# A change to a kernel

A Trainium2 kernel in raw Bass. Each change is traced through the code before it is run; then its result is given, and at the end why.

## The inputs

The reference program's inputs, by name, type and shape:

~~~text
L0_attn_x: float32 [16, 256, 128]
L0_attn_W_el: float32 [128, 24]
L0_attn_b_el: float32 [24]
L0_attn_W_le: float32 [24, 128]
L0_attn_b_le: float32 [128]
L0_ffn_router_w: float32 [64, 128]
L0_ffn_e_bias: float32 [64]
L0_ffn_Wg: float32 [64, 128, 64]
L0_ffn_Wu: float32 [64, 128, 64]
L0_ffn_Wd: float32 [64, 64, 128]
L0_ffn_SWg: float32 [128, 128]
L0_ffn_SWu: float32 [128, 128]
L0_ffn_SWd: float32 [128, 128]
~~~

## The kernel

This version passes the check below. Parts that the changes do not touch are left out, as marked.

~~~python
from contextlib import ExitStack
import concourse.bass as bass
from concourse import mybir
ALU = mybir.AluOpType
ACT = mybir.ActivationFunctionType
AX = mybir.AxisListType
F32 = mybir.dt.float32
F32R = mybir.dt.float32r
BF16 = mybir.dt.bfloat16
I32 = mybir.dt.int32
P = 128
D = 128
CODE = 24
CHECK = 12
NE = 64
NG = 8
GE = NE // NG
TOPG = 4
DI = 64
PAIR = 2
NPAIR = NE // PAIR
SCALE = 2.5
LN_EPS = 1e-5
FD_EPS = 1e-10
SCALES = (2, 4, 8, 16, 32)
BIG = 3.0e38
SIG_HALF = 2.0 ** -24
C_IDENT = 0
C_DFT = 128
C_HB = 256
C_WB = 384
C_TRI = 512
C_IOTA = 576
C_KA = 640
C_KA2 = 641
C_EIDX = 642
C_ONE = 643
C_LX = 644
NCONST = 652
def recurrent_block_kernel(nc, x, const, w_el, wle_pad, bel_col, router_t, e_bias, wgu, wd, shared, out):
    T = x.shape[0]
    NT = T // P
    NCH = 4
    CT = NT // NCH
    QT = NT // 4
    BLK = 512
    TB = BLK // P
    NB = T // BLK
    HALF = T // 2
    HB = HALF // BLK
    ND = 2 * HB
    x_rows = x.rearrange("(p j) e -> p (j e)", j=NT)
    out_rows = out.rearrange("(p j) e -> p (j e)", j=NT)
    coef_dram = nc.dram_tensor("coef_by_expert", [NE, T], F32).ap()
    with ExitStack() as ctx:
        def sb(name, shape, dt=F32):
            return ctx.enter_context(nc.sbuf_tensor(name, shape, dt))
        def sem(name):
            return ctx.enter_context(nc.semaphore(name))
        gu_ps = ctx.enter_context(nc.psum_tensor("gu_ps", [P, 4, BLK], F32))
        y_ps = ctx.enter_context(nc.psum_tensor("y_ps", [P, 4, BLK], F32))
        x_sb = sb("x_sb", [P, NT * D])
        cst = sb("cst", [P, NCONST])
# ... lines 64 to 73 left out
        xh = sb("xh", [P, T], F32R)
        xl = sb("xl", [P, T], F32R)
# ... lines 76 to 83 left out
        dim = sb("dim", [1, 4])
# ... lines 85 to 100 left out
        s_sb = sb("s_sb", [P, NT * D])
# ... lines 102 to 121 left out
        used = sb("used", [P, NCH, NE])
# ... lines 123 to 127 left out
        act_c = sb("act_c", [NE, 1])
        rk = sb("rk", [NE, 6])
        place = sb("place", [NE, NE])
        order = sb("order", [1, NE + 2 * PAIR], I32)
        nact = sb("nact", [1, 1], I32)
        WP = 3 * D
# ... lines 134 to 139 left out
        cb = [sb(f"cb{b}", [P, HALF]) for b in range(2)]
        ones = sb("ones", [P, BLK])
        sg = [sb(f"sg{b}", [P, BLK]) for b in range(2)]
        mt = [sb(f"mt{b}", [P, BLK]) for b in range(2)]
        ht = [sb(f"ht{b}", [P, BLK]) for b in range(2)]
        hh = [sb(f"hh{b}", [P, BLK], F32R) for b in range(2)]
        hl = [sb(f"hl{b}", [P, BLK], F32R) for b in range(2)]
        res = xn[:, 0:HALF]
        gt = xn[:, HALF:T].rearrange("p (b n) -> p b n", n=BLK)
        ident = cst[:, C_IDENT:C_IDENT + P]
# ... lines 150 to 193 left out
        s_ready = sem("s_ready")
        coef_ready = sem("coef_ready")
        coeft_ps_ready = sem("coeft_ps_ready")
        coeft_ready = sem("coeft_ready")
        coeft_out = [sem(f"coeft_out{c}") for c in range(NCH)]
        used_ready = sem("used_ready")
        used_ps_ready = sem("used_ps_ready")
        active_ready = sem("active_ready")
        rank_ps_ready = sem("rank_ps_ready")
        place_ready = sem("place_ready")
        order_ps_ready = sem("order_ps_ready")
        order_ready = sem("order_ready")
        sw_h_ready = sem("sw_h_ready")
        sw_l_ready = sem("sw_l_ready")
        H = []
# ... lines 209 to 211 left out
                "m_ready", "h_ready", "hh_ready", "hl_ready", "down_done", "gt_ready", "gback_ready",
                "gs_ready", "res_ready", "res_out")})
        block = ctx.enter_context(nc.Block())
        def tile(buf, j):
            return buf[:, j * D:(j + 1) * D]
        def blocks_of(h, b):
            return slice(h * HALF + b * BLK, h * HALF + (b + 1) * BLK)
        def pairs(n_active):
            return (n_active + 1) // 2
        @block.sync
        def _(sp):
            sp.dma_start(cst[:, :], const).then_inc(cst_in, 16)
            w = CT * D
            for c in range(NCH):
                sp.dma_start(x_sb[:, c * w:(c + 1) * w], x_rows[:, c * w:(c + 1) * w]).then_inc(x_in[c], 16)
            for dst, src in ((rt_sb, router_t), (wel_sb, w_el), (wle_sb, wle_pad), (bel_sb, bel_col), (sraw, shared)):
                sp.dma_start(dst[:, :], src).then_inc(small_in, 16)
            sp.dma_start(eb_sb[:, :], e_bias.to_broadcast([P, NE])).then_inc(small_in, 16)
            by_tile = coef_dram.rearrange("e (c t a p) -> e c t a p", c=NCH, a=2, p=P)
            for c in range(NCH):
                sp.wait_ge(coeft_ready, c + 1)
                for a in range(2):
                    sp.dma_start(by_tile[:, c, :, a, :],
                                 coef_t[a * NE:(a + 1) * NE, c, :].rearrange("e (t p) -> e t p", p=P)
                                 ).then_inc(coeft_out[c], 16)
            for c in range(NCH):
                sp.wait_ge(coeft_out[c], 32)
            sp.wait_ge(order_ready, 3)
            n_pairs = pairs(sp.value_load(nact[0:1, 0:1], min_val=1, max_val=NE))
            def experts(k):
                return [sp.value_load(order[0:1, bass.ds(PAIR * (k - 1) + m, 1)], min_val=0, max_val=NE - 1)
                        for m in range(PAIR)]
            gate_up = raw[:, 0:2 * D].rearrange("p (what m i) -> p m what i", what=2, m=PAIR)
            def load_weights(h, chosen):
                s = H[h]
                for m, e in enumerate(chosen):
                    pick = bass.ds(e, 1)
                    sp.dma_start(gate_up[:, m], wgu[pick].rearrange("a h w i -> (a h) w i")).then_inc(s["raw_in"], 16)
                    sp.dma_start(raw[m * DI:(m + 1) * DI, 2 * D:3 * D],
                                 wd[pick].rearrange("a i h -> (a i) h")).then_inc(s["raw_in"], 16)
            def load_coefs(h, chosen, b):
                for m, e in enumerate(chosen):
                    sp.dma_start(cb[b][m * DI:(m + 1) * DI, :],
                                 coef_dram[bass.ds(e, 1), h * HALF:(h + 1) * HALF].to_broadcast([DI, HALF])
                                 ).then_inc(H[h][f"cb_in{b}"], 16)
            for h in range(2):
                s = H[h]
                chosen = experts(1)
                if h == 1:
                    o = H[0]
                    sp.wait_ge(o["w_l_ready"], n_pairs + 1)
                load_weights(h, chosen)
                if h == 1:
                    sp.wait_ge(o["h_ready"], (n_pairs + 1) * HB)
                    sp.wait_ge(o["cb_in0"], (n_pairs + 2) // 2 * 32)
                    sp.wait_ge(o["cb_in1"], (n_pairs + 1) // 2 * 32)
                load_coefs(h, chosen, 0)
                def load_next(k, b):
                    chosen = experts(k + 1)
                    sp.wait_ge(s["w_l_ready"], k)
                    load_weights(h, chosen)
                    sp.wait_ge(s["h_ready"], k * HB)
                    load_coefs(h, chosen, b)
                load_next(1, 1)
                with sp.Fori(0, NPAIR // 2) as i:
                    for b in range(2):
                        k = i * 2 + (b + 2)
                        with sp.If(k <= n_pairs):
                            load_next(k, b)
                for g in range(HB):
                    sp.wait_ge(s["res_ready"], g + 1)
                    at = slice((h * HALF // BLK + g) * BLK, (h * HALF // BLK + g + 1) * BLK)
                    sp.dma_start(out_rows[:, at], res[:, g * BLK:(g + 1) * BLK]).then_inc(s["res_out"], 16)
            for h in range(2):
                sp.wait_ge(H[h]["res_out"], 16 * HB)
        @block.tensor
        def _(pe):
            def mm3(out_ap, lhs, rhs, start=True):
                (lh, ll), (rh, rl) = lhs, rhs
                pe.matmul(out_ap, ll, rh, start=start, stop=False, skip_group_check=True)
                pe.matmul(out_ap, lh, rl, start=False, stop=False, skip_group_check=True)
                return pe.matmul(out_ap, lh, rh, start=False, stop=True, skip_group_check=True)
            pe.wait_ge(cst_in, 16)
            def transposes(g):
                pe.wait_ge(xn_ready, g // 2 + 1)
                if g >= 4:
                    pe.wait_ge(xl_ready, g - 3)
                for t in range(TB):
                    last = pe.transpose(gu_ps[:, g % 4, t * P:(t + 1) * P], tile(xn, g * TB + t), ident)
                last.then_inc(xt_ready, 1)
            def logits(g):
                pe.wait_ge(xl_ready, g + 1)
                if g == 0:
                    pe.wait_ge(rt_l_ready, 1)
                for t in range(TB):
                    j = g * TB + t
                    at = j % CT * NE
                    last = mm3(y_ps[:, j // CT, at:at + NE], (tile(xh, j), tile(xl, j)), (rt_h[:, :], rt_l[:, :]))
                last.then_inc(logit_ready, 1)
# ... lines 311 to 315 left out
            misc = gu_ps[:, 3, :]
            pe.wait_ge(xl_ready, NB)
            pe.wait_ge(dim_ready, 1)
            pe.matmul(misc[:, 0:1], cst[0:1, C_ONE:C_ONE + 1].to_broadcast([1, P]), dim[0:1, 3:4], start=True, stop=True).then_inc(dimb_ready, 1)
            pe.wait_ge(dftf_ready, 1)
            pe.matmul(misc[:, 128:256], dft_f[:, :], dft, start=True, stop=True).then_inc(circ_ps_ready, 1)
            pe.wait_ge(circ_ready, 1)
            pe.matmul(misc[:, 256:256 + CODE], circ[:, :], wel_sb[:, :], start=True, stop=True).then_inc(cel_ps_ready, 1)
            pe.wait_ge(cel_l_ready, 1)
            for c in range(2):
# ... lines 326 to 333 left out
            for c in range(2):
                pe.wait_ge(bits_ready, c + 1)
                pe.matmul(gu_ps[:, 2 + c, :], hb_bf[:, :], bits[:, c * BLK:(c + 1) * BLK],
                          start=True, stop=True).then_inc(syn_ps_ready, 1)
            for c in range(2):
                pe.wait_ge(syn_ready, c + 1)
                pe.matmul(gu_ps[:, c, :], wb_bf[:, :], syn[:, c * BLK:(c + 1) * BLK],
                          start=True, stop=True).then_inc(wt_ps_ready, 1)
            pe.wait_ge(circ_l_ready, 1)
            pe.wait_ge(wle_l_ready, 1)
            pe.wait_ge(corr_ready, 2)
            for g in range(NB):
                if g >= 4:
                    pe.wait_ge(s_ready, g - 3)
                for t in range(TB):
                    j = g * TB + t
# ... lines 350 to 361 left out
                    last = pe.transpose(y_ps[:, c, t * P:(t + 1) * P],
                                        coef[:, c % 2, 2 * t:2 * t + 2, :].rearrange("p t e -> p (t e)"), ident)
                last.then_inc(coeft_ps_ready, 1)
            pe.wait_ge(s_ready, NB)
            pe.wait_ge(used_ready, 1)
            for c in range(NCH):
                last = pe.matmul(misc[0:NE, 0:1], used[:, c, :], cst[:, C_ONE:C_ONE + 1], start=(c == 0),
                                 stop=(c == NCH - 1))
            last.then_inc(used_ps_ready, 1)
            pe.wait_ge(active_ready, 1)
            pe.matmul(misc[0:NE, 8:9], cst[0:NE, C_TRI:C_TRI + NE], act_c[:, :], start=True, stop=True)
            pe.matmul(misc[0:NE, 9:10], cst[0:NE, C_ONE:C_ONE + 1].to_broadcast([NE, NE]), act_c[:, :],
                      start=True, stop=True).then_inc(rank_ps_ready, 1)
            pe.wait_ge(place_ready, 1)
            pe.matmul(misc[0:1, 64:64 + NE], cst[0:NE, C_EIDX:C_EIDX + 1], place[:, :],
                      start=True, stop=True).then_inc(order_ps_ready, 1)
            pe.wait_ge(order_ready, 3)
            pe.wait_ge(coeft_ready, NCH)
            pe.wait_ge(sw_l_ready, 1)
            n_pairs = pairs(pe.value_load(nact[0:1, 0:1], min_val=1, max_val=NE))
            S = (sw_h, sw_l)
            W = [(w_h[b], w_l[b]) for b in range(2)]
            def down(h, n, b, w, first):
                s = H[h]
                pe.wait_ge(s["hl_ready"], n + 1)
                wh, wl = (v[:, 2 * D:3 * D] for v in w)
                mm3(y_ps[:, b, :], (wh, wl), (hh[b % 2][:, :], hl[b % 2][:, :]),
                    start=first).then_inc(s["down_done"], 1)
            def pair(h, k, w, before):
                s = H[h]
                for b in range(HB):
                    n = k * HB + b
                    if not isinstance(n, int) or n >= 2:
                        pe.wait_ge(s["m_ready"], n - 1)
                    at = blocks_of(h, b)
                    for what, name in ((0, "g_ready"), (1, "u_ready")):
                        wh, wl = (v[:, what * D:(what + 1) * D] for v in w)
                        mm3(gu_ps[:, 2 * (b % 2) + what, :], (wh, wl), (xh[:, at], xl[:, at])).then_inc(s[name], 1)
                    if b >= 2:
                        down(h, n - 2, b - 2, w, before is None)
                    elif before is not None:
                        down(h, n - 2, b + 2, before, before is S)
            for h in range(2):
                s = H[h]
                if h == 1:
                    pe.wait_ge(H[0]["gs_ready"], HB)
                pair(h, 0, S, None)
                pe.wait_ge(s["w_l_ready"], 1)
                pair(h, 1, W[0], S)
                with pe.Fori(0, NPAIR // 2) as i:
                    for b in range(2):
                        k = i * 2 + (b + 2)
                        with pe.If(k <= n_pairs):
                            pe.wait_ge(s["w_l_ready"], k)
                            pair(h, k, W[1 - b], W[b])
                last_n = n_pairs * HB
                with pe.If((n_pairs % 2) > 0):
                    down(h, last_n + 2, 2, W[0], False)
                    down(h, last_n + 3, 3, W[0], False)
                with pe.Else():
                    down(h, last_n + 2, 2, W[1], False)
                    down(h, last_n + 3, 3, W[1], False)
                for g in range(HB):
                    pe.wait_ge(s["gt_ready"], g + 1)
                    for t in range(TB):
                        last = pe.transpose(gu_ps[:, g, t * P:(t + 1) * P], gt[:, g, t * P:(t + 1) * P], ident)
                    last.then_inc(s["gback_ready"], 1)
        @block.scalar
        def _(act):
            def chain(ins, count):
                ins.then_inc(act_step, 1)
                act.wait_ge(act_step, count)
# ... lines 434 to 441 left out
            for g in range(NB):
                act.wait_ge(xt_ready, g + 1)
                act.activation(xh[:, g * BLK:(g + 1) * BLK], gu_ps[:, g % 4, :], ACT.Copy).then_inc(xh_ready, 1)
            for c in range(NCH):
                act.wait_ge(logit_ready, 2 * c + 2)
# ... lines 447 to 452 left out
            act.wait_ge(circ_ps_ready, 1)
            act.activation(circ[:, :], gu_ps[:, 3, 128:256], ACT.Copy).then_inc(circ_ready, 1)
            act.wait_ge(circ_ready, 1)
            act.activation(circ_h[:, :], circ[:, :], ACT.Copy).then_inc(circ_h_ready, 1)
# ... lines 457 to 461 left out
            for g in range(NB):
                act.wait_ge(s_ps_ready, g + 1)
                act.activation(s_sb[:, g * BLK:(g + 1) * BLK], gu_ps[:, g % 4, :], ACT.Copy).then_inc(s_ready, 1)
            for c in range(NCH):
                act.wait_ge(coeft_ps_ready, c + 1)
                act.activation(coef_t[:, c, :], y_ps[:, c, :], ACT.Copy).then_inc(coeft_ready, 1)
            act.wait_ge(order_ready, 3)
            n_pairs = pairs(act.value_load(nact[0:1, 0:1], min_val=1, max_val=NE))
            def split_high(h, k, b):
                s = H[h]
                act.wait_ge(s["raw_in"], 64 * k)
                act.activation(w_h[b][:, :], raw[:, :], ACT.Copy).then_inc(s["w_h_ready"], 1)
            def high(h, n, b):
                s = H[h]
                act.wait_ge(s["h_ready"], n + 1)
                if not isinstance(n, int) or n >= 2:
                    act.wait_ge(s["down_done"], n - 1)
                act.activation(hh[b % 2][:, :], ht[b % 2][:, :], ACT.Copy).then_inc(s["hh_ready"], 1)
            def pair(h, k, nxt):
                s = H[h]
                for b in range(HB):
                    n = k * HB + b
                    act.wait_ge(s["g_ready"], n + 1)
                    act.activation(sg[b % 2][:, :], gu_ps[:, 2 * (b % 2), :], ACT.Silu).then_inc(s["silu_ready"], 1)
                    if not isinstance(n, int) or n >= 1:
                        high(h, n - 1, (b - 1) % HB)
                    if b == 2:
                        if not isinstance(k, int) or k >= 2:
                            act.wait_ge(s["down_done"], k * HB)
                        split_high(h, k + 1, nxt)
            for h in range(2):
                s = H[h]
                pair(h, 0, 0)
                pair(h, 1, 1)
                with act.Fori(0, NPAIR // 2) as i:
                    for b in range(2):
                        k = i * 2 + (b + 2)
                        with act.If(k <= n_pairs):
                            pair(h, k, b)
                high(h, n_pairs * HB + (HB - 1), HB - 1)
                act.wait_ge(s["down_done"], (n_pairs + 1) * HB)
                for g in range(HB):
                    act.activation(gt[:, g, :], y_ps[:, g, :], ACT.Silu).then_inc(s["gt_ready"], 1)
        @block.vector
        def _(dve):
            steps = [0]
            def then(ins):
                steps[0] += 1
                ins.then_inc(dve_step, 1)
                dve.wait_ge(dve_step, steps[0])
# ... lines 512 to 548 left out
            then(dve.tensor_reduce(mm2[:, 1:2], mm[:, 1, :], AX.X, ALU.min))
            dve.tensor_scalar(mm2[:, 1:2], mm2[:, 1:2], -1.0, None, ALU.mult).then_inc(mm_ready, 1)
            for g in range(NB):
                dve.wait_ge(xh_ready, g + 1)
# ... lines 553 to 565 left out
            for i, sc in enumerate(SCALES):
                then(dve.tensor_scalar(over[0:1, 0:sc * sc], blk[0:1, 0:sc * sc], cnt[0:1, i:i + 1], None, ALU.is_gt))
                then(dve.tensor_reduce(sums[0:1, i:i + 1], over[0:1, 0:sc * sc], AX.X, ALU.add))
            dve.tensor_scalar(sums[0:1, 0:5], sums[0:1, 0:5], 1.0, None, ALU.max).then_inc(cnt_ready, 1)
            dve.wait_ge(ln_ready, 1)
            then(dve.tensor_tensor(sums[0:1, 0:5], cnt[0:1, 0:5], cst[0:1, C_LX:C_LX + 5], ALU.mult))
            then(dve.tensor_reduce(dim[0:1, 0:1], sums[0:1, 0:5], AX.X, ALU.add))
            dve.tensor_scalar(dim[0:1, 3:4], dim[0:1, 0:1], 1.0, 2.0, ALU.max, ALU.min).then_inc(dim_ready, 1)
            dve.wait_ge(dimb_ready, 1)
            then(dve.tensor_copy(dimc[:, :], gu_ps[:, 3, 0:1]))
# ... lines 576 to 591 left out
            dve.tensor_copy(hb_bf[:, :], cst[:, C_HB:C_HB + P]).then_inc(hbwb_ready, 1)
            dve.tensor_copy(wb_bf[:, :], cst[:, C_WB:C_WB + P]).then_inc(hbwb_ready, 1)
            dve.wait_ge(wle_h_ready, 1)
            dve.tensor_tensor(wle_l[:, :], wle_sb[:, :], wle_h[:, :].bitcast(F32), ALU.subtract).then_inc(wle_l_ready, 1)
            dve.wait_ge(sw_h_ready, 1)
            dve.tensor_tensor(sw_l[:, :], sraw[:, :], sw_h[:, :].bitcast(F32), ALU.subtract).then_inc(sw_l_ready, 1)
            dve.wait_ge(circ_h_ready, 1)
            dve.tensor_tensor(circ_l[:, :], circ[:, :], circ_h[:, :].bitcast(F32), ALU.subtract).then_inc(circ_l_ready, 1)
# ... lines 600 to 605 left out
            for c in range(2):
                dve.wait_ge(lat_ready, c + 1)
                dve.tensor_scalar(bits[:, c * BLK:(c + 1) * BLK], gu_ps[:, c, :], bel_sb[:, 0:1], SIG_HALF,
                                  ALU.add, ALU.is_gt).then_inc(bits_ready, 1)
            for c in range(2):
                dve.wait_ge(syn_ps_ready, c + 1)
                dve.tensor_scalar(syn[:, c * BLK:(c + 1) * BLK], gu_ps[:, 2 + c, :], 0.5, None, ALU.is_gt)\
                   .then_inc(syn_ready, 1)
            for c in range(2):
                at = slice(c * BLK, (c + 1) * BLK)
                dve.wait_ge(wt_ps_ready, c + 1)
                then(dve.scalar_tensor_tensor(pat[:, at], gu_ps[:, c, :], 3.5, syn[:, at], ALU.is_le, ALU.mult))
                dve.tensor_tensor(corr[:, at], bits[:, at], pat[:, at], ALU.not_equal).then_inc(corr_ready, 1)
            for c in range(NCH):
                sc = score[:, c * CT:(c + 1) * CT, :]
# ... lines 621 to 659 left out
                dve.tensor_tensor(coef[:, c % 2, :, :], wsel[:, :, :],
                                  winv[:, :].unsqueeze(2).to_broadcast([P, CT, NE]), ALU.mult).then_inc(coef_ready, 1)
            dve.tensor_scalar(used[:, :, :], anyc[:, :, :], -BIG, None, ALU.is_equal).then_inc(used_ready, 1)
            misc = gu_ps[:, 3, :]
            dve.wait_ge(used_ps_ready, 1)
            dve.tensor_scalar(act_c[:, :], misc[0:NE, 0:1], 0.5, None, ALU.is_gt).then_inc(active_ready, 1)
            dve.wait_ge(rank_ps_ready, 1)
            then(dve.tensor_copy(rk[:, 0:2], misc[0:NE, 8:10]))
            then(dve.tensor_tensor(rk[:, 2:3], rk[:, 1:2], rk[:, 0:1], ALU.subtract))
            then(dve.tensor_tensor(rk[:, 2:3], rk[:, 2:3], cst[0:NE, C_EIDX:C_EIDX + 1], ALU.add))
            then(dve.tensor_tensor(rk[:, 3:4], rk[:, 0:1], rk[:, 2:3], ALU.subtract))
            then(dve.tensor_tensor(rk[:, 3:4], rk[:, 3:4], act_c[:, :], ALU.mult))
            then(dve.tensor_tensor(rk[:, 4:5], rk[:, 3:4], rk[:, 2:3], ALU.add))
            dve.tensor_scalar(place[:, :], cst[0:NE, C_IOTA:C_IOTA + NE], rk[:, 4:5], None, ALU.is_equal)\
               .then_inc(place_ready, 1)
            dve.tensor_copy(nact[:, :], rk[0:1, 1:2]).then_inc(order_ready, 1)
            dve.wait_ge(order_ps_ready, 1)
            dve.tensor_copy(order[0:1, 0:NE], misc[0:1, 64:64 + NE]).then_inc(order_ready, 1)
            dve.wait_ge(order_ready, 2)
            dve.tensor_copy(dim[0:1, 1:2], dim[0:1, 0:1]).then_inc(order_ready, 1)
            dve.wait_ge(order_ready, 3)
            n_pairs = pairs(dve.value_load(nact[0:1, 0:1], min_val=1, max_val=NE))
            def split_low(h, k, b):
                s = H[h]
                dve.wait_ge(s["w_h_ready"], k)
                dve.tensor_tensor(w_l[b][:, :], raw[:, :], w_h[b][:, :].bitcast(F32), ALU.subtract)\
                   .then_inc(s["w_l_ready"], 1)
            def low(h, n, b):
                s = H[h]
                dve.wait_ge(s["hh_ready"], n + 1)
                dve.tensor_tensor(hl[b % 2][:, :], ht[b % 2][:, :], hh[b % 2][:, :].bitcast(F32), ALU.subtract)\
                   .then_inc(s["hl_ready"], 1)
            def pair(h, k, nxt):
                s = H[h]
                for b in range(HB):
                    n = k * HB + b
                    dve.wait_ge(s["silu_ready"], n + 1)
                    dve.wait_ge(s["u_ready"], n + 1)
                    if not isinstance(n, int) or n >= 2:
                        dve.wait_ge(s["h_ready"], n - 1)
                    dve.tensor_tensor(mt[b % 2][:, :], gu_ps[:, 2 * (b % 2) + 1, :], sg[b % 2][:, :], ALU.mult)\
                       .then_inc(s["m_ready"], 1)
                    if not isinstance(n, int) or n >= 1:
                        low(h, n - 1, (b - 1) % HB)
                    if b == 2:
                        split_low(h, k + 1, nxt)
            for h in range(2):
                s = H[h]
                pair(h, 0, 0)
                pair(h, 1, 1)
                with dve.Fori(0, NPAIR // 2) as i:
                    for b in range(2):
                        k = i * 2 + (b + 2)
                        with dve.If(k <= n_pairs):
                            pair(h, k, b)
                low(h, n_pairs * HB + (HB - 1), HB - 1)
                for g in range(HB):
                    at = slice(g * BLK, (g + 1) * BLK)
                    of = slice(h * HALF + g * BLK, h * HALF + (g + 1) * BLK)
                    dve.wait_ge(s["gback_ready"], g + 1)
                    if h == 1:
                        dve.wait_ge(H[0]["res_out"], 16 * HB)
                    dve.tensor_tensor(res[:, at], gu_ps[:, g, :], s_sb[:, of], ALU.mult).then_inc(s["gs_ready"], 1)
                    dve.wait_ge(s["gs_ready"], g + 1)
                    dve.tensor_tensor(res[:, at], res[:, at], x_sb[:, of], ALU.add).then_inc(s["res_ready"], 1)
        @block.gpsimd
        def _(pool):
            pool.memset(ones[:, :], 1.0).then_inc(pool_step, 1)
            pool.wait_ge(pool_step, 1)
            pool.wait_ge(mm_ready, 1)
            pool.partition_all_reduce(mmr[:, :], mm2[:, :], P, bass.bass_isa.ReduceOp.max).then_inc(mmr_ready, 1)
            pool.wait_ge(order_ready, 3)
            n_pairs = pairs(pool.value_load(nact[0:1, 0:1], min_val=1, max_val=NE))
            def pair(h, k, b_cb):
                s = H[h]
                for b in range(HB):
                    n = k * HB + b
                    pool.wait_ge(s["m_ready"], n + 1)
                    if not isinstance(n, int) or n >= 2:
                        pool.wait_ge(s["hl_ready"], n - 1)
                    if b_cb is None:
                        pool.tensor_tensor(ht[b % 2][:, :], mt[b % 2][:, :], ones[:, :], ALU.mult)\
                            .then_inc(s["h_ready"], 1)
                    else:
                        pool.tensor_tensor(ht[b % 2][:, :], mt[b % 2][:, :], cb[b_cb][:, b * BLK:(b + 1) * BLK],
                                           ALU.mult).then_inc(s["h_ready"], 1)
            for h in range(2):
                s = H[h]
                if h == 1:
                    pool.wait_ge(H[0]["hl_ready"], (n_pairs + 1) * HB)
                pair(h, 0, None)
                pool.wait_ge(s["cb_in0"], 32)
                pair(h, 1, 0)
                with pool.Fori(0, NPAIR // 2) as i:
                    for b in range(2):
                        k = i * 2 + (b + 2)
                        with pool.If(k <= n_pairs):
                            pool.wait_ge(s[f"cb_in{1 - b}"], i * 32 + 32 * (b + 1))
                            pair(h, k, 1 - b)
def _constants():
# ... lines 760 to 788 left out
def kernel(L0_attn_x, L0_attn_W_el, L0_attn_b_el, L0_attn_W_le, L0_attn_b_le, L0_ffn_router_w, L0_ffn_e_bias,
# ... lines 790 to 814 left out
    args = {n: nc.dram_tensor(f"in_{n}", a.shape, mybir.dt.from_np(a.dtype), kind="ExternalInput").ap()
            for n, a in arrays.items()}
    out = nc.dram_tensor("out_y", arrays["x"].shape, F32, kind="ExternalOutput").ap()
# ... lines 818 to 821 left out
~~~

## The check

Each version is built for the chip and then run in the instruction-level simulator with its race detector on. The run must end, and the outputs must be finite and agree with the reference within bounds. A version can fail by a data race, a semaphore race, a deadlock, NaN or inf, wrong values, a read of memory that it has not written, or a refusal by the build. The simulator fills memory that was never written with NaN and refuses most reads of bytes that still belong to an earlier tile. The race detector takes semaphore waits and drains, with what follows from them, as order. Queue order serves between TensorE's matmuls and transposes, except in the row-tile case below; on another engine it does not order a compute instruction's write after an earlier compute instruction's read, whatever the distance. It also counts as data races, when nothing orders them, two engines on one PSUM bank and 32-partition quadrant, reads included; two matmuls from different row tiles of one tiling mode into one bank and quadrant; and two Pool instructions in which different Q7 cores both read or both write the same 16 partitions, the cores being counted from each operand's start partition. A wait on an engine's compute instruction covers its earlier compute instructions. Most reads of SBUF or PSUM bytes last written under another tensor's name are refused, padding included.

## Change 1, to the kernel above

~~~diff
--- before.py
+++ after.py
@@ -212,6 +212,7 @@
                 "m_ready", "h_ready", "hh_ready", "hl_ready", "down_done", "gt_ready", "gback_ready",
                 "gs_ready", "res_ready", "res_out")})
         block = ctx.enter_context(nc.Block())
+        listing = y_ps[:, 3, :]
         def tile(buf, j):
             return buf[:, j * D:(j + 1) * D]
         def blocks_of(h, b):
@@ -236,7 +237,7 @@
                                  ).then_inc(coeft_out[c], 16)
             for c in range(NCH):
                 sp.wait_ge(coeft_out[c], 32)
-            sp.wait_ge(order_ready, 3)
+            sp.wait_ge(order_ready, 2)
             n_pairs = pairs(sp.value_load(nact[0:1, 0:1], min_val=1, max_val=NE))
             def experts(k):
                 return [sp.value_load(order[0:1, bass.ds(PAIR * (k - 1) + m, 1)], min_val=0, max_val=NE - 1)
@@ -254,6 +255,11 @@
                     sp.dma_start(cb[b][m * DI:(m + 1) * DI, :],
                                  coef_dram[bass.ds(e, 1), h * HALF:(h + 1) * HALF].to_broadcast([DI, HALF])
                                  ).then_inc(H[h][f"cb_in{b}"], 16)
+            def store_results(h):
+                for g in range(HB):
+                    sp.wait_ge(H[h]["res_ready"], g + 1)
+                    at = slice(h * HALF + g * BLK, h * HALF + (g + 1) * BLK)
+                    sp.dma_start(out_rows[:, at], res[:, g * BLK:(g + 1) * BLK]).then_inc(H[h]["res_out"], 16)
             for h in range(2):
                 s = H[h]
                 chosen = experts(1)
@@ -273,15 +279,14 @@
                     sp.wait_ge(s["h_ready"], k * HB)
                     load_coefs(h, chosen, b)
                 load_next(1, 1)
+                if h == 1:
+                    store_results(0)
                 with sp.Fori(0, NPAIR // 2) as i:
                     for b in range(2):
                         k = i * 2 + (b + 2)
                         with sp.If(k <= n_pairs):
                             load_next(k, b)
-                for g in range(HB):
-                    sp.wait_ge(s["res_ready"], g + 1)
-                    at = slice((h * HALF // BLK + g) * BLK, (h * HALF // BLK + g + 1) * BLK)
-                    sp.dma_start(out_rows[:, at], res[:, g * BLK:(g + 1) * BLK]).then_inc(s["res_out"], 16)
+            store_results(1)
             for h in range(2):
                 sp.wait_ge(H[h]["res_out"], 16 * HB)
         @block.tensor
@@ -362,50 +367,61 @@
                     last = pe.transpose(y_ps[:, c, t * P:(t + 1) * P],
                                         coef[:, c % 2, 2 * t:2 * t + 2, :].rearrange("p t e -> p (t e)"), ident)
                 last.then_inc(coeft_ps_ready, 1)
-            pe.wait_ge(s_ready, NB)
-            pe.wait_ge(used_ready, 1)
-            for c in range(NCH):
-                last = pe.matmul(misc[0:NE, 0:1], used[:, c, :], cst[:, C_ONE:C_ONE + 1], start=(c == 0),
-                                 stop=(c == NCH - 1))
-            last.then_inc(used_ps_ready, 1)
-            pe.wait_ge(active_ready, 1)
-            pe.matmul(misc[0:NE, 8:9], cst[0:NE, C_TRI:C_TRI + NE], act_c[:, :], start=True, stop=True)
-            pe.matmul(misc[0:NE, 9:10], cst[0:NE, C_ONE:C_ONE + 1].to_broadcast([NE, NE]), act_c[:, :],
-                      start=True, stop=True).then_inc(rank_ps_ready, 1)
-            pe.wait_ge(place_ready, 1)
-            pe.matmul(misc[0:1, 64:64 + NE], cst[0:NE, C_EIDX:C_EIDX + 1], place[:, :],
-                      start=True, stop=True).then_inc(order_ps_ready, 1)
-            pe.wait_ge(order_ready, 3)
-            pe.wait_ge(coeft_ready, NCH)
-            pe.wait_ge(sw_l_ready, 1)
-            n_pairs = pairs(pe.value_load(nact[0:1, 0:1], min_val=1, max_val=NE))
             S = (sw_h, sw_l)
             W = [(w_h[b], w_l[b]) for b in range(2)]
+            def count_uses():
+                pe.wait_ge(coeft_ready, NCH)
+                pe.wait_ge(used_ready, 1)
+                for c in range(NCH):
+                    last = pe.matmul(listing[0:NE, 0:1], used[:, c, :], cst[:, C_ONE:C_ONE + 1], start=(c == 0),
+                                     stop=(c == NCH - 1))
+                last.then_inc(used_ps_ready, 1)
+            def rank():
+                pe.wait_ge(active_ready, 1)
+                pe.matmul(listing[0:NE, 8:9], cst[0:NE, C_TRI:C_TRI + NE], act_c[:, :], start=True, stop=True)
+                pe.matmul(listing[0:NE, 9:10], cst[0:NE, C_ONE:C_ONE + 1].to_broadcast([NE, NE]), act_c[:, :],
+                          start=True, stop=True).then_inc(rank_ps_ready, 1)
+            def list_experts():
+                pe.wait_ge(place_ready, 1)
+                pe.matmul(listing[0:1, 64:64 + NE], cst[0:NE, C_EIDX:C_EIDX + 1], place[:, :],
+                          start=True, stop=True).then_inc(order_ps_ready, 1)
             def down(h, n, b, w, first):
                 s = H[h]
                 pe.wait_ge(s["hl_ready"], n + 1)
+                if first and h == 1:
+                    pe.wait_ge(H[0]["gs_ready"], b + 1)
                 wh, wl = (v[:, 2 * D:3 * D] for v in w)
                 mm3(y_ps[:, b, :], (wh, wl), (hh[b % 2][:, :], hl[b % 2][:, :]),
                     start=first).then_inc(s["down_done"], 1)
+            def gate_up(h, n, b, w):
+                s = H[h]
+                if not isinstance(n, int) or n >= 2:
+                    pe.wait_ge(s["m_ready"], n - 1)
+                at = blocks_of(h, b)
+                for what, name in ((0, "g_ready"), (1, "u_ready")):
+                    wh, wl = (v[:, what * D:(what + 1) * D] for v in w)
+                    mm3(gu_ps[:, 2 * (b % 2) + what, :], (wh, wl), (xh[:, at], xl[:, at])).then_inc(s[name], 1)
             def pair(h, k, w, before):
-                s = H[h]
                 for b in range(HB):
                     n = k * HB + b
-                    if not isinstance(n, int) or n >= 2:
-                        pe.wait_ge(s["m_ready"], n - 1)
-                    at = blocks_of(h, b)
-                    for what, name in ((0, "g_ready"), (1, "u_ready")):
-                        wh, wl = (v[:, what * D:(what + 1) * D] for v in w)
-                        mm3(gu_ps[:, 2 * (b % 2) + what, :], (wh, wl), (xh[:, at], xl[:, at])).then_inc(s[name], 1)
+                    gate_up(h, n, b, w)
                     if b >= 2:
-                        down(h, n - 2, b - 2, w, before is None)
-                    elif before is not None:
+                        down(h, n - 2, b - 2, w, False)
+                    else:
                         down(h, n - 2, b + 2, before, before is S)
-            for h in range(2):
-                s = H[h]
-                if h == 1:
-                    pe.wait_ge(H[0]["gs_ready"], HB)
-                pair(h, 0, S, None)
+            def down_last(h, b):
+                n = n_pairs * HB + b
+                with pe.If((n_pairs % 2) > 0):
+                    down(h, n, b, W[0], False)
+                with pe.Else():
+                    down(h, n, b, W[1], False)
+            def turn_back(h, g):
+                pe.wait_ge(H[h]["gt_ready"], g + 1)
+                for t in range(TB):
+                    last = pe.transpose(y_ps[:, g, t * P:(t + 1) * P], gt[:, g, t * P:(t + 1) * P], ident)
+                last.then_inc(H[h]["gback_ready"], 1)
+            def rest_of_half(h):
+                s = H[h]
                 pe.wait_ge(s["w_l_ready"], 1)
                 pair(h, 1, W[0], S)
                 with pe.Fori(0, NPAIR // 2) as i:
@@ -414,18 +430,41 @@
                         with pe.If(k <= n_pairs):
                             pe.wait_ge(s["w_l_ready"], k)
                             pair(h, k, W[1 - b], W[b])
-                last_n = n_pairs * HB
-                with pe.If((n_pairs % 2) > 0):
-                    down(h, last_n + 2, 2, W[0], False)
-                    down(h, last_n + 3, 3, W[0], False)
-                with pe.Else():
-                    down(h, last_n + 2, 2, W[1], False)
-                    down(h, last_n + 3, 3, W[1], False)
-                for g in range(HB):
-                    pe.wait_ge(s["gt_ready"], g + 1)
-                    for t in range(TB):
-                        last = pe.transpose(gu_ps[:, g, t * P:(t + 1) * P], gt[:, g, t * P:(t + 1) * P], ident)
-                    last.then_inc(s["gback_ready"], 1)
+            pe.wait_ge(sw_l_ready, 1)
+            pe.wait_ge(s_ready, NB)
+            count_uses()
+            gate_up(0, 0, 0, S)
+            rank()
+            gate_up(0, 1, 1, S)
+            list_experts()
+            gate_up(0, 2, 2, S)
+            down(0, 0, 0, S, True)
+            gate_up(0, 3, 3, S)
+            pe.wait_ge(order_ready, 2)
+            down(0, 1, 1, S, True)
+            n_pairs = pairs(pe.value_load(nact[0:1, 0:1], min_val=1, max_val=NE))
+            rest_of_half(0)
+            last_n = n_pairs * HB
+            pe.wait_ge(H[0]["m_ready"], last_n + 3)
+            gate_up(1, 0, 0, S)
+            down_last(0, 2)
+            pe.wait_ge(H[0]["m_ready"], last_n + 4)
+            gate_up(1, 1, 1, S)
+            down_last(0, 3)
+            turn_back(0, 0)
+            turn_back(0, 1)
+            gate_up(1, 2, 2, S)
+            turn_back(0, 2)
+            down(1, 0, 0, S, True)
+            gate_up(1, 3, 3, S)
+            turn_back(0, 3)
+            down(1, 1, 1, S, True)
+            rest_of_half(1)
+            down_last(1, 2)
+            turn_back(1, 0)
+            down_last(1, 3)
+            for g in range(1, HB):
+                turn_back(1, g)
         @block.scalar
         def _(act):
             def chain(ins, count):
@@ -465,43 +504,72 @@
             for c in range(NCH):
                 act.wait_ge(coeft_ps_ready, c + 1)
                 act.activation(coef_t[:, c, :], y_ps[:, c, :], ACT.Copy).then_inc(coeft_ready, 1)
-            act.wait_ge(order_ready, 3)
-            n_pairs = pairs(act.value_load(nact[0:1, 0:1], min_val=1, max_val=NE))
             def split_high(h, k, b):
                 s = H[h]
                 act.wait_ge(s["raw_in"], 64 * k)
                 act.activation(w_h[b][:, :], raw[:, :], ACT.Copy).then_inc(s["w_h_ready"], 1)
             def high(h, n, b):
                 s = H[h]
+                if isinstance(n, int) and n < 2:
+                    if h == 1:
+                        act.wait_ge(H[0]["down_done"], last_n + (n + 3))
+                else:
+                    act.wait_ge(s["down_done"], n - 1)
                 act.wait_ge(s["h_ready"], n + 1)
-                if not isinstance(n, int) or n >= 2:
-                    act.wait_ge(s["down_done"], n - 1)
                 act.activation(hh[b % 2][:, :], ht[b % 2][:, :], ACT.Copy).then_inc(s["hh_ready"], 1)
+            def silu(h, n, b):
+                s = H[h]
+                act.wait_ge(s["g_ready"], n + 1)
+                act.activation(sg[b % 2][:, :], gu_ps[:, 2 * (b % 2), :], ACT.Silu).then_inc(s["silu_ready"], 1)
             def pair(h, k, nxt):
-                s = H[h]
                 for b in range(HB):
                     n = k * HB + b
-                    act.wait_ge(s["g_ready"], n + 1)
-                    act.activation(sg[b % 2][:, :], gu_ps[:, 2 * (b % 2), :], ACT.Silu).then_inc(s["silu_ready"], 1)
-                    if not isinstance(n, int) or n >= 1:
-                        high(h, n - 1, (b - 1) % HB)
+                    silu(h, n, b)
+                    high(h, n - 1, (b - 1) % HB)
                     if b == 2:
                         if not isinstance(k, int) or k >= 2:
-                            act.wait_ge(s["down_done"], k * HB)
+                            act.wait_ge(H[h]["down_done"], k * HB)
                         split_high(h, k + 1, nxt)
-            for h in range(2):
-                s = H[h]
-                pair(h, 0, 0)
+            def activate(h, g):
+                act.wait_ge(H[h]["down_done"], last_n + (g + 1))
+                act.activation(gt[:, g, :], y_ps[:, g, :], ACT.Silu).then_inc(H[h]["gt_ready"], 1)
+            def rest_of_half(h):
                 pair(h, 1, 1)
                 with act.Fori(0, NPAIR // 2) as i:
                     for b in range(2):
                         k = i * 2 + (b + 2)
                         with act.If(k <= n_pairs):
                             pair(h, k, b)
-                high(h, n_pairs * HB + (HB - 1), HB - 1)
-                act.wait_ge(s["down_done"], (n_pairs + 1) * HB)
-                for g in range(HB):
-                    act.activation(gt[:, g, :], y_ps[:, g, :], ACT.Silu).then_inc(s["gt_ready"], 1)
+            silu(0, 0, 0)
+            silu(0, 1, 1)
+            high(0, 0, 0)
+            silu(0, 2, 2)
+            high(0, 1, 1)
+            silu(0, 3, 3)
+            high(0, 2, 2)
+            split_high(0, 1, 0)
+            act.wait_ge(order_ready, 2)
+            n_pairs = pairs(act.value_load(nact[0:1, 0:1], min_val=1, max_val=NE))
+            last_n = n_pairs * HB
+            rest_of_half(0)
+            silu(1, 0, 0)
+            high(0, last_n + 3, 3)
+            activate(0, 0)
+            activate(0, 1)
+            silu(1, 1, 1)
+            high(1, 0, 0)
+            activate(0, 2)
+            activate(0, 3)
+            silu(1, 2, 2)
+            high(1, 1, 1)
+            split_high(1, 1, 0)
+            silu(1, 3, 3)
+            high(1, 2, 2)
+            rest_of_half(1)
+            activate(1, 0)
+            high(1, last_n + 3, 3)
+            for g in range(1, HB):
+                activate(1, g)
         @block.vector
         def _(dve):
             steps = [0]
@@ -660,11 +728,10 @@
                 dve.tensor_tensor(coef[:, c % 2, :, :], wsel[:, :, :],
                                   winv[:, :].unsqueeze(2).to_broadcast([P, CT, NE]), ALU.mult).then_inc(coef_ready, 1)
             dve.tensor_scalar(used[:, :, :], anyc[:, :, :], -BIG, None, ALU.is_equal).then_inc(used_ready, 1)
-            misc = gu_ps[:, 3, :]
             dve.wait_ge(used_ps_ready, 1)
-            dve.tensor_scalar(act_c[:, :], misc[0:NE, 0:1], 0.5, None, ALU.is_gt).then_inc(active_ready, 1)
+            dve.tensor_scalar(act_c[:, :], listing[0:NE, 0:1], 0.5, None, ALU.is_gt).then_inc(active_ready, 1)
             dve.wait_ge(rank_ps_ready, 1)
-            then(dve.tensor_copy(rk[:, 0:2], misc[0:NE, 8:10]))
+            then(dve.tensor_copy(rk[:, 0:2], listing[0:NE, 8:10]))
             then(dve.tensor_tensor(rk[:, 2:3], rk[:, 1:2], rk[:, 0:1], ALU.subtract))
             then(dve.tensor_tensor(rk[:, 2:3], rk[:, 2:3], cst[0:NE, C_EIDX:C_EIDX + 1], ALU.add))
             then(dve.tensor_tensor(rk[:, 3:4], rk[:, 0:1], rk[:, 2:3], ALU.subtract))
@@ -674,11 +741,7 @@
                .then_inc(place_ready, 1)
             dve.tensor_copy(nact[:, :], rk[0:1, 1:2]).then_inc(order_ready, 1)
             dve.wait_ge(order_ps_ready, 1)
-            dve.tensor_copy(order[0:1, 0:NE], misc[0:1, 64:64 + NE]).then_inc(order_ready, 1)
-            dve.wait_ge(order_ready, 2)
-            dve.tensor_copy(dim[0:1, 1:2], dim[0:1, 0:1]).then_inc(order_ready, 1)
-            dve.wait_ge(order_ready, 3)
-            n_pairs = pairs(dve.value_load(nact[0:1, 0:1], min_val=1, max_val=NE))
+            dve.tensor_copy(order[0:1, 0:NE], listing[0:1, 64:64 + NE]).then_inc(order_ready, 1)
             def split_low(h, k, b):
                 s = H[h]
                 dve.wait_ge(s["w_h_ready"], k)
@@ -689,65 +752,102 @@
                 dve.wait_ge(s["hh_ready"], n + 1)
                 dve.tensor_tensor(hl[b % 2][:, :], ht[b % 2][:, :], hh[b % 2][:, :].bitcast(F32), ALU.subtract)\
                    .then_inc(s["hl_ready"], 1)
-            def pair(h, k, nxt):
-                s = H[h]
+            def times_up(h, n, b):
+                s = H[h]
+                if isinstance(n, int) and n < 2:
+                    if h == 1:
+                        dve.wait_ge(H[0]["h_ready"], last_n + (n + 3))
+                else:
+                    dve.wait_ge(s["h_ready"], n - 1)
+                dve.wait_ge(s["silu_ready"], n + 1)
+                dve.wait_ge(s["u_ready"], n + 1)
+                dve.tensor_tensor(mt[b % 2][:, :], gu_ps[:, 2 * (b % 2) + 1, :], sg[b % 2][:, :], ALU.mult)\
+                   .then_inc(s["m_ready"], 1)
+            def pair(h, k, nxt, after=None):
                 for b in range(HB):
                     n = k * HB + b
-                    dve.wait_ge(s["silu_ready"], n + 1)
-                    dve.wait_ge(s["u_ready"], n + 1)
-                    if not isinstance(n, int) or n >= 2:
-                        dve.wait_ge(s["h_ready"], n - 1)
-                    dve.tensor_tensor(mt[b % 2][:, :], gu_ps[:, 2 * (b % 2) + 1, :], sg[b % 2][:, :], ALU.mult)\
-                       .then_inc(s["m_ready"], 1)
-                    if not isinstance(n, int) or n >= 1:
-                        low(h, n - 1, (b - 1) % HB)
+                    times_up(h, n, b)
+                    low(h, n - 1, (b - 1) % HB)
                     if b == 2:
                         split_low(h, k + 1, nxt)
-            for h in range(2):
-                s = H[h]
-                pair(h, 0, 0)
-                pair(h, 1, 1)
+                    if after is not None:
+                        after(b)
+            def scale_code(h, g):
+                if h == 1 and g == 0:
+                    dve.wait_ge(H[0]["res_out"], 16 * HB)
+                dve.wait_ge(H[h]["gback_ready"], g + 1)
+                dve.tensor_tensor(res[:, g * BLK:(g + 1) * BLK], y_ps[:, g, :], s_sb[:, blocks_of(h, g)], ALU.mult)\
+                   .then_inc(H[h]["gs_ready"], 1)
+            def add_input(h, g):
+                at = slice(g * BLK, (g + 1) * BLK)
+                dve.wait_ge(H[h]["gs_ready"], g + 1)
+                dve.tensor_tensor(res[:, at], res[:, at], x_sb[:, blocks_of(h, g)], ALU.add)\
+                   .then_inc(H[h]["res_ready"], 1)
+            def rest_of_half(h, after=None):
+                pair(h, 1, 1, after)
                 with dve.Fori(0, NPAIR // 2) as i:
                     for b in range(2):
                         k = i * 2 + (b + 2)
                         with dve.If(k <= n_pairs):
                             pair(h, k, b)
-                low(h, n_pairs * HB + (HB - 1), HB - 1)
-                for g in range(HB):
-                    at = slice(g * BLK, (g + 1) * BLK)
-                    of = slice(h * HALF + g * BLK, h * HALF + (g + 1) * BLK)
-                    dve.wait_ge(s["gback_ready"], g + 1)
-                    if h == 1:
-                        dve.wait_ge(H[0]["res_out"], 16 * HB)
-                    dve.tensor_tensor(res[:, at], gu_ps[:, g, :], s_sb[:, of], ALU.mult).then_inc(s["gs_ready"], 1)
-                    dve.wait_ge(s["gs_ready"], g + 1)
-                    dve.tensor_tensor(res[:, at], res[:, at], x_sb[:, of], ALU.add).then_inc(s["res_ready"], 1)
+            times_up(0, 0, 0)
+            times_up(0, 1, 1)
+            low(0, 0, 0)
+            times_up(0, 2, 2)
+            low(0, 1, 1)
+            times_up(0, 3, 3)
+            low(0, 2, 2)
+            split_low(0, 1, 0)
+            dve.wait_ge(order_ready, 2)
+            n_pairs = pairs(dve.value_load(nact[0:1, 0:1], min_val=1, max_val=NE))
+            last_n = n_pairs * HB
+            rest_of_half(0)
+            times_up(1, 0, 0)
+            low(0, last_n + 3, 3)
+            times_up(1, 1, 1)
+            low(1, 0, 0)
+            scale_code(0, 0)
+            scale_code(0, 1)
+            times_up(1, 2, 2)
+            low(1, 1, 1)
+            scale_code(0, 2)
+            split_low(1, 1, 0)
+            times_up(1, 3, 3)
+            low(1, 2, 2)
+            scale_code(0, 3)
+            rest_of_half(1, lambda b: add_input(0, b))
+            scale_code(1, 0)
+            low(1, last_n + 3, 3)
+            add_input(1, 0)
+            for g in range(1, HB):
+                scale_code(1, g)
+                add_input(1, g)
         @block.gpsimd
         def _(pool):
             pool.memset(ones[:, :], 1.0).then_inc(pool_step, 1)
             pool.wait_ge(pool_step, 1)
             pool.wait_ge(mm_ready, 1)
             pool.partition_all_reduce(mmr[:, :], mm2[:, :], P, bass.bass_isa.ReduceOp.max).then_inc(mmr_ready, 1)
-            pool.wait_ge(order_ready, 3)
-            n_pairs = pairs(pool.value_load(nact[0:1, 0:1], min_val=1, max_val=NE))
+            def weigh(h, n, b, b_cb):
+                s = H[h]
+                if isinstance(n, int) and n < 2:
+                    if h == 1:
+                        pool.wait_ge(H[0]["hl_ready"], last_n + (n + 3))
+                else:
+                    pool.wait_ge(s["hl_ready"], n - 1)
+                pool.wait_ge(s["m_ready"], n + 1)
+                by = ones[:, :] if b_cb is None else cb[b_cb][:, b * BLK:(b + 1) * BLK]
+                pool.tensor_tensor(ht[b % 2][:, :], mt[b % 2][:, :], by, ALU.mult).then_inc(s["h_ready"], 1)
             def pair(h, k, b_cb):
-                s = H[h]
                 for b in range(HB):
-                    n = k * HB + b
-                    pool.wait_ge(s["m_ready"], n + 1)
-                    if not isinstance(n, int) or n >= 2:
-                        pool.wait_ge(s["hl_ready"], n - 1)
-                    if b_cb is None:
-                        pool.tensor_tensor(ht[b % 2][:, :], mt[b % 2][:, :], ones[:, :], ALU.mult)\
-                            .then_inc(s["h_ready"], 1)
-                    else:
-                        pool.tensor_tensor(ht[b % 2][:, :], mt[b % 2][:, :], cb[b_cb][:, b * BLK:(b + 1) * BLK],
-                                           ALU.mult).then_inc(s["h_ready"], 1)
+                    weigh(h, k * HB + b, b, b_cb)
             for h in range(2):
                 s = H[h]
-                if h == 1:
-                    pool.wait_ge(H[0]["hl_ready"], (n_pairs + 1) * HB)
                 pair(h, 0, None)
+                if h == 0:
+                    pool.wait_ge(order_ready, 2)
+                    n_pairs = pairs(pool.value_load(nact[0:1, 0:1], min_val=1, max_val=NE))
+                    last_n = n_pairs * HB
                 pool.wait_ge(s["cb_in0"], 32)
                 pair(h, 1, 0)
                 with pool.Fori(0, NPAIR // 2) as i:
~~~

### Trace

1. The hunks, in order.
 - A new name `listing = y_ps[:, 3, :]`, an alias of bank 3 of `y_ps`.
 - SP: its wait on `order_ready` drops from 3 to 2. `store_results` is factored out; half 0's stores move into half 1, after `load_next(1, 1)`.
 - PE: ranking moves from `gu_ps` bank 3 to `listing`, interleaved with half 0's shared-expert `gate_up`. Half 1's first pair overlaps half 0's tail, `turn_back` writes `y_ps` instead of `gu_ps`, and `down` gains a `gs_ready` wait.
 - ACT: unrolled first pair, `activate` per bank, new waits in `high`.
 - DVE: ranking reads `listing`, the `dim` copy goes, and `times_up`, `scale_code` and `add_input` are split out.
 - Pool: `weigh` carries cross-half waits, and the `n_pairs` load moves after pair 0.
 The geometry follows from `HB = 4` (four `y_ps` banks, one per block).

2. Is bank 3 free for `listing`? Its last users are the transposes for c=3 and ACT's copy to `coef_t`. `count_uses` waits `coeft_ready` at NCH, which covers that copy. `rank` waits `active_ready`, so DVE has read column 0. `list_experts` waits `place_ready`, after DVE copied columns 8:10. The next PE write of bank 3 is `down(0, 3, 3, ..)` in pair 1, after `pe.wait_ge(order_ready, 2)`, hence after DVE's read of 64:128. Closed.

3. Do the accumulate bits survive? The Trainium skill's PSUM page says a first matmul clears the bits of its whole bank and quadrants, not data. The four counting matmuls run consecutively in bank 3, the interleaved `gate_up` being in `gu_ps`. The two `rank` matmuls each start in bank 3, so column 8's data stays. `down` starts with `start=True` on each bank in both halves. No open group is cleared.

4. `order_ready` at 2: DVE increments once at `nact` and once at `order`; both are needed for 2, and the second is on `order` itself. The removed copy wrote only `dim[0:1, 1:2]`, which no printed line reads. Both loads have their writer covered.

5. First trips on half 0.
 - PE runs `gate_up` 0 and 1 between ranking steps; `gate_up(0, 2)` needs m≥1.
 - DVE reaches `times_up(0, 0, 0)` only after the `order` copy, whose `order_ps_ready` PE issued before that wait.
 - `down(0, 0)` needs hl 1: DVE `low` needs hh 1, ACT does silu 0 and 1 then `high` 0, which needs h 1 from Pool, which needs m 1. All are earlier.
 - `times_up` 3 needs u 4, after `down` 0. `high(0, 2)` needs down_done 1.
 - `split_high(0, 1, 0)` needs raw_in 64 (four DMAs of 16), and SP needs only `order_ready` and the coefficient stores.
 - Pair 1: `high(0, 3)` needs down_done 2, from `down(0, 1)`, before `rest_of_half(0)`. No cycle.
 Early `gate_up` writes `gu_ps` after `s_ready` at NB and `corr_ready` at 2. The old misc reads are gone.

6. Middle trip k=2, n=8..11: `gate_up` n waits m n-1, so silu and `times_up` of n-2 have read that bank pair. ACT's split into W[0] waits down_done 8, covering n=7, the last down with W[0]. `high`, `times_up` and `weigh` now wait before their input wait instead of after, with the same thresholds. Unchanged order.

7. The turn to half 1, L = `last_n`.
 - `gate_up(1, 0)` waits H0 m at L+3, so `times_up` L+2 freed banks 0 and 1; `gate_up(1, 1)` waits L+4 for banks 2 and 3.
 - `sg[0]` is rewritten only after `g_ready`, behind the same PE wait.
 - `mt[0]`: H0 h at L+3. `ht[0]`: H0 hl at L+3. `hh[0]`: H0 down_done at L+3. Each covers n=L+2; for n=1 the value is L+4, covering L+3.
 - `hl[0]` is rewritten after hh 1 of H1, itself behind down_done.
 - `split_high(1, 1, 0)` rewrites W[0] after `activate(0, 3)`, which waited down_done L+4, so all half-0 downs are done.
 The buffers hand over correctly.

8. Could these new waits form a loop? `down_last(0, 3)` needs hl L+4. DVE gives it after `times_up(1, 0)`, which needs silu 1 and u 1 of H1; PE issued `gate_up(1, 0)` already, and ACT's silu precedes `high(0, L+3)`, needing down_done L+2, issued in the pair loop. Then `activate(0, 0)` and `activate(0, 1)` need L+1 and L+2; `silu(1, 1)` needs `gate_up(1, 1)`, after hl L+3 and m L+4. `turn_back(0, 0)` and `turn_back(0, 1)` need only gt. DVE's `scale_code(0, 0)` follows `low(1, 0)`, whose hh needs Pool's first H1 block. `down(1, 0)` needs hl 1 and gs 1, both before DVE's wait for `gate_up(1, 3)`. `scale_code(0, 2)` needs `turn_back(0, 2)`, placed before `down(1, 0)`; `down(1, 1)` needs hl 2, given before that scale. `scale_code(0, 3)` needs `turn_back(0, 3)`, before `down(1, 1)`. The order runs through.

9. PSUM on `y_ps` in the turn: `turn_back(0, g)` waits gt g+1, so ACT has read bank g. `scale_code` reads after gback. The starting `down(1, b)` waits gs b+1, so DVE is off bank b: 1 and 2 in pair 0; 3 and 4 in pair 1, where `before is S` keeps `first` true. Different banks serve ACT and PE meanwhile.

10. `store_results(0)` blocks SP inside half 1. It needs res_ready 1..4, from `add_input(0, b)` in DVE's pair 1. That pair's split 2 needs raw_in 128 and pair 2 needs `cb_in1`; both loads are in `load_next(1, 1)`, before the stores. That load needs H1 w_l 1 and h 4, from pair 0. `res` is read back by `add_input` after its `gs_ready` wait. Half 1 reuses `res` after `res_out` 64, the sum of all four stores. Slices of `out_rows` equal the old ones.

11. The end: `activate(1, 0)` needs down_done L+1; `turn_back(1, 0)` needs gt 1 while DVE's `low(1, L+3)` waits behind `scale_code(1, 0)`, which that transpose releases before `down_last(1, 3)` asks for hl L+4. `gt` is rewritten after H1 downs from down_done L+1 on, which follow the half-0 transposes on PE. In the remaining banks 1..3, activation, transpose and scaling alternate by semaphore. Operands: Pool touches only SBUF, DVE has one PSUM input each. `last_n` is assigned before each use. No tensor is added.

12. Omitted lines (150 to 193 among them) could hold aliases; the printed buffers are their own tensors, so nothing is inferred. The riskiest new access is `down(1, b, b, S, True)` overwriting a bank DVE may still scale; `pe.wait_ge(H[0]["gs_ready"], b + 1)` closes it. No fault stands, so the forecast is a pass.

Verdict before the run: it passes the check (chance of passing: 88 in 100).

### Result

The version passed the check.

## Why change 1 passed

A near version deadlocked:

~~~text
DeadlockException: Deadlock detected!
simulate(): machine quiescent with 10 timeline(s) still parked — deadlock:
  Core 0: DVE waits for ACT, ACT waits for SP, SP waits for DVE.
  The program has branches, so an instruction said to be still to come may never run.
  Core 0: DVE is stuck at I-2828 (TensorTensor, kernel.py:748): w_h_ready_1 (Sem184) is 1 and must be >= 2. ACT I-1864 (Activation, kernel.py:510) would add 1, but ACT is stuck at it; 2 more instructions would add to it.
[cut]
~~~

From that version to this one:

~~~diff
--- before.py
+++ after.py
@@ -273,6 +273,4 @@
                     sp.wait_ge(o["cb_in1"], (n_pairs + 1) // 2 * 32)
                 load_coefs(h, chosen, 0)
-                if h == 1:
-                    store_results(0)
                 def load_next(k, b):
                     chosen = experts(k + 1)
@@ -282,4 +280,6 @@
                     load_coefs(h, chosen, b)
                 load_next(1, 1)
+                if h == 1:
+                    store_results(0)
                 with sp.Fori(0, NPAIR // 2) as i:
                     for b in range(2):
~~~

The place most likely to break was SP blocking on half 0's results inside half 1. `store_results(0)` waits `res_ready`, which DVE raises in `add_input(0, b)`, called as `after(b)` in `pair(1, 1, 1, after)`. At b == 2 that pair runs `split_low(h, k + 1, nxt)` with k + 1 = 2, which waits `w_h_ready` 2. ACT's `split_high` for it waits `raw_in` 64 * 2 = 128, and the second 64 comes from `load_next(1, 1)`. So `load_next(1, 1)` has to be issued before SP blocks, and here the line stands first.

In the near version `store_results(0)` stood before `load_next`. `add_input(0, 0)` and `add_input(0, 1)` run, then DVE stops at `split_low` before `after(2)`, while SP needs `res_ready` 3. The message shows it: `w_h_ready_1` is 1 and must be >= 2, ACT I-1864 would add 1 but is stuck, and "DVE waits for ACT, ACT waits for SP, SP waits for DVE". The SP and ACT waits are cut from the message; the code supplies them.

`load_next(1, 1)` itself needs half 1's `w_l_ready` 1 and `h_ready` 4, both raised without the stores. The rule comes from the code: a queue that blocks cannot issue its later loads.

The trace in hindsight. Step 10 decided it: "both loads are in `load_next(1, 1)`, before the stores" is the order whose reversal deadlocked. Its counts hold: `raw_in` 128, `w_l_ready` 1, `h_ready` 4, `res_out` 64. The handover in step 7 and the bank order in step 9 also match the code. One clause is false: step 12 says that the printed buffers are their own tensors, but the printed lines make `res` and `gt` views of `xn`, its first and second half. The diff leaves these views as they were and they do not overlap each other, so the slip did not change the forecast. Step 12 named the starting `down` of half 1 as the riskiest access; the `gs_ready` wait does guard its bank, but the near version failed at the store order instead. The pass settles the doubt of a loop in steps 8 and 10 for the simulator; a chip run is not run. Step 12 mentions left-out lines without resting on them.

To carry over. When stores that wait for results are moved into a queue that also issues loads, check whether the instructions producing those results first need a load standing later in that same queue.
